# A change to a kernel

A Trainium2 kernel in raw Bass. Each change is traced through the code before it is run; then its result is given, and at the end why.

## The inputs

From the reference program:

~~~python
kernel_name = 'mk_hybrid_d1_jaxref_r4_a5b6dc'
~~~

The reference program's inputs, by name, type and shape:

~~~text
L0_attn_a_x: float32 [8, 512, 256]
L0_attn_a_w_qkv: float32 [256, 768]
L0_attn_a_q_scale: float32 [16]
L0_attn_a_k_scale: float32 [16]
L0_attn_a_w_proj: float32 [256, 256]
L0_attn_a_b_proj: float32 [256]
L0_attn_b_W_in: float32 [256, 1024]
L0_attn_b_K_conv: float32 [4, 1, 512]
L0_attn_b_b_conv: float32 [512]
L0_attn_b_W_x: float32 [256, 96]
L0_attn_b_W_dt: float32 [64, 512]
L0_attn_b_b_dt: float32 [512]
L0_attn_b_A_log: float32 [512, 16]
L0_attn_b_D: float32 [512]
L0_attn_b_W_out: float32 [512, 256]
L0_attn_b_b_out: float32 [256]
L0_ffn_W1: float32 [1024, 256]
L0_ffn_b1: float32 [1024]
L0_ffn_W2: float32 [256, 1024]
L0_ffn_b2: float32 [256]
~~~

## The kernel

This version passes the check below. Parts that the changes do not touch are left out, as marked.

~~~python
import numpy as np
import concourse.bass as bass
from concourse import mybir
from contextlib import ExitStack
FP32 = mybir.dt.float32
FP16 = mybir.dt.float16
ALU = mybir.AluOpType
ACT = mybir.ActivationFunctionType
AX = mybir.AxisListType
BATCH, SEQ, DIM = 8, 512, 256
P = 128
TT = SEQ // P
KC = DIM // P
HEADS = 16
HD = DIM // HEADS
HALF = HD // 2
ROWS = 64
D_INNER = 512
DT = D_INNER // P
NS = 16
RANK = 64
XD = RANK + 2 * NS
FF = 1024
FC = FF // P
CONV = 4
PAD = (CONV - 1) // 2
LN_EPS = 1e-5
RMS_EPS = 1e-6
EXP_LN = "natural_log_exp_and_others"
Q_EPS = 1e-5
SHIFT = 3 * HD
GROUP = 4
PSLOTS = 8
QK_HIGH_AT = 6
ROPE_AT = 4
LAG = 2
HSLOTS = 3
LN_BOUND = 256.0
MAX_LOGIT_UNSHIFTED = 60.0
def hybrid_block(nc, t, out, cos_t, sin_t, bt_scratch):
    x_d, y_d = t["L0_attn_a_x"], out
    with ExitStack() as ctx:
        def sb(name, shape, dt=FP32):
            return ctx.enter_context(nc.sbuf_tensor(name, shape, dt))
        def sem(name):
            return ctx.enter_context(nc.semaphore(name))
# ... lines 47 to 87 left out
        vaug = sb("vaug", [P, TT, HEADS, 2 * HD])
# ... lines 89 to 107 left out
        prob = arena[:, :].rearrange("p (s k q) -> p s k q", s=PSLOTS, k=2)
        W = TT * SEQ
# ... lines 110 to 120 left out
        LN = {"a": (0, xn, xt_a, (0, 1)), "b": (1, on, xt_b, (4, 5))}
# ... lines 122 to 131 left out
        ps = ctx.enter_context(nc.psum_tensor("ps", [P, 8, SEQ], FP32))
# ... lines 133 to 135 left out
        def col(i, n=1):
            return sc[:, i:i + n]
        UNITS = 2 * HEADS
        NG = HEADS // GROUP
        PVS = UNITS // GROUP
        def unit(i):
            g, pair, j = i // (2 * GROUP), i // GROUP % 2, i % GROUP
            return g * GROUP + j, 2 * pair
        STATE_BANK = [4, 5, 7]
        Y_BANK = [4, 5, 7, 4]
        QK_BANK = [0, 1, 2, 3, 0, 1, 2, 3]
        V_BANK, QKV_BANK = [2, 2, 3, 3], [0, 1, 2, 3]
        WX_BANK, X_BANK, C_BANK, DT_BANK, RES_BANK = 4, [5, 6, 7, 4], 5, [6, 7, 4, 5], [6, 7, 6, 7]
        n_loads = [0]
        def stand_alone(eng):
            eng.sem_inc(s["waited"], 1)
        def qk_evac(j):
            dst = (qt, kt)[j // 4]
            return dst[:, (j % 4) * 2:(j % 4) * 2 + 2, :], psh[QK_BANK[j]].rearrange("p (a n) -> p a n", a=2)
        def tile_bank(bank, tt):
            return ps[:, bank + tt // 2, (tt % 2) * DIM:(tt % 2 + 1) * DIM]
        def heads_view(flat):
            return flat.rearrange("p (a h d) -> p a h d", a=2 * TT, d=HD)
# ... lines 159 to 171 left out
        def iterations(eng, pre, body):
            pre(0)
            body(0, True, False, True)
            with eng.Fori(1, BATCH - 1) as b:
                body(b, True, True, True)
            body(BATCH - 1, True, True, False)
            body(BATCH, False, True, False)
        def ln_set(kind, b):
            if kind == "attn":
                return "a", b if isinstance(b, int) and b < 2 else b * 2 - 2
            if kind == "ffn2":
                return "a", BATCH + b - 1 if isinstance(b, int) and b >= BATCH - 1 else b * 2 + 1
            return "b", b * 2 if kind == "ffn1" else b * 2 + 1
        @block.sync
        def _(sp):
# ... lines 187 to 222 left out
            def load_b_row(m, n):
                if n >= 2:
                    sp.wait_ge(s["dbu"], m * NS + n - 1)
                    stand_alone(sp)
                sp.dma_start(bbc[:, n % 2, :], bt_scratch[n, :].partition_broadcast(P)).then_inc(s[("bload0", "bload1")[n % 2]], 16)
            def load_x(b):
                sp.dma_start(xa[:, :, :], x_d[b].rearrange("(a p) n -> p a n", p=P)).then_inc(s["ld_x"], 16)
            def body(b, has_a, has_m, has_next):
                if has_m:
                    for n in range(2, NS):
# ... lines 233 to 254 left out
        def _(pool):
# ... lines 256 to 258 left out
            for m in (identf, identh):
                nc.gpsimd.affine_select(out=m[:, :], in_=m[:, :], compare_op=ALU.not_equal, fill=1.0,
                                        base=0, pattern=[[-1, P]], channel_multiplier=1).then_inc(s["setup_p"], 1)
            nc.gpsimd.memset(vaug[:, :, :, HD:2 * HD], 1.0).then_inc(s["setup_p"], 1)
            nc.gpsimd.memset(ones8[:, :], 1.0).then_inc(s["setup_p"], 1)
            nc.gpsimd.memset(decay[:, :, :, 0:1], 0.0).then_inc(s["setup_p"], 1)
            nc.gpsimd.memset(yo[:, 0, 0:1], 0.0).then_inc(s["store"], 16)
            def add_bias(dst, bias, kind, b, done):
                st, i = ln_set(kind, b)
                pool.wait_ge(s["xn_" + st], i + 1)
                nc.gpsimd.tensor_tensor(dst[:, :, :], dst[:, :, :],
                                        bias[:, :].unsqueeze(1).to_broadcast([P, TT, DIM]),
                                        ALU.add).then_inc(s[done], 1)
# ... lines 272 to 292 left out
            def pre(b):
                add_bias(xa, bproj, "attn", b, "bias_proj")
                q_k_rotated(b)
            def body(b, has_a, has_m, has_next):
                if has_m:
                    pool.wait_ge(s["du"], b * DT)
# ... lines 299 to 326 left out
        def _(act):
# ... lines 328 to 331 left out
            def ln_scale(kind, b):
                st, i = ln_set(kind, b)
                w = LN[st][0]
                act.wait_ge(s["mv_" + st], i + 1)
                nc.scalar.activation(lnv[:, w, :], mv[:, w, :, 1], ACT.Ln, bias=col(EPS_LN)).then_inc(s["lnv_" + st], 1)
                act.wait_ge(s["lnv_" + st], i + 1)
                nc.scalar.activation(rstd[:, w, :], lnv[:, w, :], ACT.Exp, scale=-0.5).then_inc(s["rstd_" + st], 1)
            def ln_high(kind, b):
                st, i = ln_set(kind, b)
                _, _, xt, (bank, _) = LN[st]
                act.wait_ge(s["xt_" + st], i + 1)
                nc.scalar.activation(xt[:, 0, :, :], ps[:, bank:bank + 2, :], ACT.Copy).then_inc(s["hi_" + st], 1)
            def hidden_chunk(which, i, f):
                bank = (None, 6, 2)[which] + f % 2
                act.wait_ge(s[f"up{which}"], i * FC + f + 1)
                if f >= 4:
                    act.wait_ge(s[f"hlo{which}"], i * FC + f - 3)
                nc.scalar.activation(hid[:, f % 4, :], ps[:, bank, :], ACT.Relu,
                                     bias=b1[:, f:f + 1], scale=col(S_H)).then_inc(s[f"hid{which}"], 1)
                nc.scalar.activation(h_hi[:, f, :], ps[:, bank, :], ACT.Relu,
                                     bias=b1[:, f:f + 1], scale=col(S_H)).then_inc(s[f"hhi{which}"], 1)
            def qkv_out(b, tt):
                q4 = qk.rearrange("p (a b) n -> p a b n", a=2)
                s4 = sq.rearrange("p (a b n) -> p a b n", a=2, b=TT)
                act.wait_ge(s["qkv"], b * TT + tt + 1)
                pq = ps[:, QKV_BANK[tt], :].rearrange("p (a n) -> p a n", a=2)
                nc.scalar.activation(q4[:, :, tt, :], pq, ACT.Copy, scale=col(A_QKV)).then_inc(s["qkev"], 1)
                nc.scalar.activation(s4[:, :, tt, :], pq, ACT.Square, scale=col(A_QKV)).then_inc(s["msq_sq"], 1)
            def rms_scale(b):
                act.wait_ge(s["msq_red"], b + 1)
                nc.scalar.activation(msq[:, :], msq[:, :], ACT.Ln, bias=col(EPS_RMS), scale=1.0 / HD).then_inc(s["msq_ln"], 1)
                act.wait_ge(s["msq_ln"], b + 1)
                nc.scalar.activation(rms[:, :], msq[:, :], ACT.Exp, scale=-0.5).then_inc(s["msq_rs"], 1)
            def qk_high(b):
                act.wait_ge(s["roped"], b + 1)
                for a in range(2):
                    step = 2 - a
                    src = rot[:, a * TT * DIM:(a + 1) * TT * DIM].rearrange("p (h d) -> p h d", d=HD)
                    for c in range(2):
                        o = c * step * HD
                        nc.scalar.activation(qka[:, a, :, o:o + HD], src, ACT.Copy).then_inc(s["qhi"], 1)
            def qk_even(b):
                for j in range(0, 8, 2):
                    act.wait_ge(s["qktp"], b * 8 + j + 1)
                    nc.scalar.activation(*qk_evac(j), ACT.Copy).then_inc(s["qkta"], 1)
            def pre(b):
                ln_scale("attn", b)
                ln_high("attn", b)
                for tt in range(TT):
                    qkv_out(b, tt)
                rms_scale(b)
                qk_high(b)
                qk_even(b)
            def x_out(b, d):
                act.wait_ge(s["xin"], b * DT + d + 1)
                nc.scalar.activation(xs[:, d, :], ps[:, X_BANK[d], :], ACT.Copy, scale=col(A_IN)).then_inc(s["xcp"], 1)
            def softplus_exp(b, d):
                act.wait_ge(s["zc"], b * DT + d + 1)
                nc.scalar.activation(zs[:, d, :], zs[:, d, :], ACT.Exp).then_inc(s["ez"], 1)
            def softplus_ln(b):
                for d in range(DT):
                    act.wait_ge(s["ez"], b * DT + d + 1)
                    nc.scalar.activation(zs[:, d, :], zs[:, d, :], ACT.Ln, bias=1.0).then_inc(s["lz"], 1)
            def res_out(b, d):
                act.wait_ge(s["res"], b * DT + d + 1)
                nc.scalar.activation(sres[:, d, :], ps[:, RES_BANK[d], :], ACT.Copy, scale=col(A_IN)).then_inc(s["rescp"], 1)
            def body(b, has_a, has_m, has_next):
                def decays(m, n):
                    if n == 0:
                        act.wait_ge(s["delta"], (m + 1) * DT)
                    if n >= 2:
                        act.wait_ge(s["scan"], m * NS + n - 1)
                    for d in range(DT):
                        ins = nc.scalar.activation(decay[:, n % 2, d, 1:SEQ], delta[:, d, 1:SEQ], ACT.Exp,
                                                   scale=aneg[:, d, n:n + 1])
                    ins.then_inc(s["decay"], 1)
                def numerators(i):
                    act.wait_ge(s["score"], b * UNITS + i + 1)
                    if i >= PSLOTS:
                        act.wait_ge(s["pv"], b * PVS + (i - PSLOTS) // GROUP + 1)
                    bank = 2 * (i % 2)
                    nc.scalar.activation(prob[:, i % PSLOTS, :, :], ps[:, bank:bank + 2, :], ACT.Exp,
                                         scale=col(LOGIT)).then_inc(s["prob"], 1)
                for n in range(1, NS + LAG):
                    if has_m and n + 1 < NS:
# ... lines 417 to 424 left out
                if has_a:
# ... lines 426 to 429 left out
                    for f in range(FC):
# ... lines 431 to 434 left out
                        if has_m and f == 6:
                            ln_scale("ffn2", b)
                        if has_next and f == 7:
                            qkv_out(b + 1, 0)
                        hidden_chunk(1, b, f)
                    if has_next:
                        for tt in range(1, TT):
                            qkv_out(b + 1, tt)
# ... lines 443 to 448 left out
                for f in range(FC):
                    if has_a and f == 2:
                        ln_high("scan", b)
                    if has_next and f == 3:
                        rms_scale(b + 1)
                    if has_a and f == 3:
                        act.wait_ge(s["xdp"], b + 1)
                        if has_m:
                            act.wait_ge(s["bstore"], 16 * b)
                        nc.scalar.activation(xdbl[:, :], ps[0:XD, WX_BANK, :], ACT.Copy, scale=sc[0:XD, A_X:A_X + 1]).then_inc(s["xdev"], 1)
                    if has_a and f in (3, 4):
                        x_out(b, 2 * (f - 3))
                        x_out(b, 2 * (f - 3) + 1)
                    if has_next and f == QK_HIGH_AT:
                        qk_high(b + 1)
                    if has_a and f in (6, 7):
                        softplus_exp(b, 2 * (f - 6))
                        softplus_exp(b, 2 * (f - 6) + 1)
                    if has_a and f == 7:
                        softplus_ln(b)
                    if has_m:
                        hidden_chunk(2, b - 1, f)
                if has_a:
                    for d in range(DT):
                        act.wait_ge(s["conv"], b * DT + d + 1)
                        nc.scalar.activation(u[:, d, :], u[:, d, :], ACT.Silu, bias=bconv[:, d:d + 1]).then_inc(s["uu"], 1)
                    res_out(b, 0)
                    res_out(b, 1)
                    nc.scalar.preload_act_table_set(EXP_LN)
                    decays(b, 0)
                    res_out(b, 2)
                    res_out(b, 3)
                    decays(b, 1)
                if has_next:
                    qk_even(b + 1)
            iterations(act, pre, body)
        @block.vector
        def _(dve):
# ... lines 487 to 490 left out
            def link(ins):
                k[0] += 1
                ins.then_inc(s["setup_ev"], 1)
                dve.wait_ge(s["setup_ev"], k[0])
# ... lines 495 to 506 left out
            link(v.tensor_scalar(reddiag[:, 0:8], identf[0:8, 0:8], red[:, 0:1], None, ALU.mult))
            v.tensor_scalar(reddiag[:, 8:16], identf[0:8, 0:8], red[:, 1:2], None, ALU.mult).then_inc(s["setup_v"], 1)
            dve.wait_ge(s["setup_r"], 2)
            link(v.tensor_copy(col(0, 3), ps[:, 1, 0:3]))
# ... lines 511 to 539 left out
            dve.wait_ge(s["setup_a"], 1)
            v.tensor_scalar(aneg[:, :, :], aneg[:, :, :], -1.0, None, ALU.mult).then_inc(s["setup_v"], 1)
            for f in range(8):
                dve.wait_ge(s["setup_t"], f + 1)
# ... lines 544 to 551 left out
            def guard(b):
# ... lines 553 to 557 left out
                dve.wait_ge(s["guard_m"], (b + 1) * n)
                v.tensor_scalar(qka[:, 0, :, SHIFT], rowmax[:, :], -1.0, None, ALU.mult).then_inc(s["guard_h"], 1)
                dve.wait_ge(s["guard_h"], b + 1)
                v.scalar_tensor_tensor(qka[:, 0, :, SHIFT + 1], rowmax[:, :], -1.0, qka[:, 0, :, SHIFT],
# ... lines 562 to 565 left out
            def ln_stats(kind, b, src):
                st, i = ln_set(kind, b)
                w = LN[st][0]
                for tt in range(TT):
                    ins = v.bn_stats(bnst[:, w, tt, :], src[:, tt, :])
                ins.then_inc(s["stats_" + st], 1)
                dve.wait_ge(s["stats_" + st], i + 1)
                stand_alone(dve)
                for tt in range(TT):
                    ins = v.bn_aggr(mv[:, w, tt, :], bnst[:, w, tt, :])
                ins.then_inc(s["mv_" + st], 1)
            def ln_norm(kind, b, src):
                st, i = ln_set(kind, b)
                w, rows, _, _ = LN[st]
                dve.wait_ge(s["rstd_" + st], i + 1)
                for tt in range(TT):
                    ins = v.tensor_scalar(rows[:, tt, :], src[:, tt, :], mv[:, w, tt, 0:1], rstd[:, w, tt:tt + 1],
                                          ALU.subtract, ALU.mult)
                ins.then_inc(s["xn_" + st], 1)
            def ln_low(kind, b):
                st, i = ln_set(kind, b)
                _, _, xt, (bank, _) = LN[st]
                dve.wait_ge(s["hi_" + st], i + 1)
                v.tensor_tensor(xt[:, 1, :, :], ps[:, bank:bank + 2, :], xt[:, 0, :, :], ALU.subtract).then_inc(s["lo_" + st], 1)
            def hidden_low(which, i, f):
                dve.wait_ge(s[f"hhi{which}"], i * FC + f + 1)
                v.tensor_tensor(h_lo[:, f, :], hid[:, f % 4, :], h_hi[:, f, :], ALU.subtract).then_inc(s[f"hlo{which}"], 1)
            def ffn_out(which, i, rows, bias):
                dve.wait_ge(s[f"down{which}"], i + which)
                dve.wait_ge(s[bias], i + 1)
                for tt in range(TT):
                    v.scalar_tensor_tensor(rows[:, tt, :], tile_bank((None, 4, 0)[which], tt), col(INV_S), rows[:, tt, :],
                                           ALU.mult, ALU.add).then_inc(s[f"fout{which}"], 1)
            def scan_step(m, n):
                dve.wait_ge(s["decay"], m * NS + n + 1)
                dve.wait_ge(s["dbu"], m * NS + n + 1)
                flat = hst[:, n % HSLOTS, :, :].rearrange("p d t -> p (d t)")
                v.tensor_tensor_scan(flat, decay[:, n % 2, :, :].rearrange("p d t -> p (d t)"), flat, 0.0,
                                     ALU.mult, ALU.add).then_inc(s["scan"], 1)
            def acc_step(m, n):
                for tt in range(TT):
                    dve.wait_ge(s["htp"], (m * NS + n) * TT + tt + 1)
                    src = ps[:, STATE_BANK[(n * TT + tt) % 3], :]
                    if n == 0:
                        ins = v.tensor_scalar(acc[:, tt, :], src, ctok[:, tt, n:n + 1], None, ALU.mult)
                    else:
                        ins = v.scalar_tensor_tensor(acc[:, tt, :], src, ctok[:, tt, n:n + 1], acc[:, tt, :],
                                                     ALU.mult, ALU.add)
                    ins.then_inc(s["accd"], 1)
            def group_out(b, g):
                dve.wait_ge(s["pv"], b * PVS + 2 * g + 2)
                if g >= 1:
                    dve.wait_ge(s["otp"], b * NG + g)
                v.tensor_copy(ot, ps[:, 6, :]).then_inc(s["oev"], 1)
            def group_norm(b, g):
                dve.wait_ge(s["otp"], b * NG + g + 1)
                o4 = ps[:, 6, :].rearrange("p (t j r) -> p t j r", t=TT, j=GROUP)
                v.reciprocal(rden[:, :, :], o4[:, :, :, HD]).then_inc(s["rden"], 1)
                dve.wait_ge(s["rden"], b * NG + g + 1)
                v.tensor_tensor(on[:, :, g * GROUP * HD:(g + 1) * GROUP * HD].rearrange("p t (j d) -> p t j d", j=GROUP),
                                o4[:, :, :, 0:HD], rden[:, :, :].unsqueeze(3).to_broadcast([P, TT, GROUP, HD]),
                                ALU.mult).then_inc(s["on"], 1)
            def values_out(b):
                for tt in range(TT):
                    dve.wait_ge(s["qkv_v"], b * TT + tt // 2 * 2 + 2)
                    v.tensor_scalar(vaug[:, tt, :, 0:HD], tile_bank(V_BANK[0], tt).rearrange("p (h d) -> p h d", d=HD),
                                    col(A_QKV), None, ALU.mult).then_inc(s["vev"], 1)
            def mean_squares(b):
                dve.wait_ge(s["msq_sq"], (b + 1) * TT)
                v.tensor_reduce(msq[:, :], sq.rearrange("p (a d) -> p a d", d=HD), AX.X, ALU.add).then_inc(s["msq_red"], 1)
            def rope_cos(b):
                dve.wait_ge(s["qn"], b + 1)
                v.tensor_tensor(heads_view(sq), heads_view(qn),
                                ropec[:, :, :, :].rearrange("p a b d -> p (a b) d").unsqueeze(2)
                                .to_broadcast([P, 2 * TT, HEADS, HD]), ALU.mult).then_inc(s["ropea"], 1)
            def qk_low(b):
                dve.wait_ge(s["qhi"], 4 * (b + 1))
                for a in range(2):
                    o = (1 + a) * HD
                    src = rot[:, a * TT * DIM:(a + 1) * TT * DIM].rearrange("p (h d) -> p h d", d=HD)
                    v.tensor_tensor(qka[:, a, :, o:o + HD], src, qka[:, a, :, 0:HD], ALU.subtract).then_inc(s["qlo"], 1)
            def qk_odd(b, which):
                for j in which:
                    dve.wait_ge(s["qktp"], b * 8 + j + 1)
                    v.tensor_copy(*qk_evac(j)).then_inc(s["qktv"], 1)
            def qk_guard(b):
                with dve.If(need_max == 1):
                    guard(b)
                with dve.Else():
                    dve.sem_inc(s["waited"], 1)
            def pre(b):
                dve.wait_ge(s["ld_x"], 16 * (b + 1))
                ln_stats("attn", b, xa)
                ln_norm("attn", b, xa)
                ln_low("attn", b)
                values_out(b)
                mean_squares(b)
                rope_cos(b)
                qk_low(b)
                qk_odd(b, (1, 3, 5, 7))
                qk_guard(b)
            def conv_tile(b, d):
                dve.wait_ge(s["xcp"], b * DT + d + 1)
                v.tensor_scalar(u[:, d, :], xs[:, d, :], kconv[:, d, PAD:PAD + 1], None, ALU.mult).then_inc(s["conv1"], 1)
                others = [j for j in range(CONV) if j != PAD]
                for i, j in enumerate(others):
                    dve.wait_ge(s["conv1"], (b * DT + d) * len(others) + i + 1)
                    o = j - PAD
                    to, frm = slice(max(0, -o), SEQ - max(0, o)), slice(max(0, o), SEQ + min(0, o))
                    v.scalar_tensor_tensor(u[:, d, to], xs[:, d, frm], kconv[:, d, j:j + 1], u[:, d, to], ALU.mult,
                                           ALU.add).then_inc(s["conv1"] if i + 1 < len(others) else s["conv"], 1)
            def body(b, has_a, has_m, has_next):
                m = b - 1
                for n in range(NS + 1 + LAG):
                    k = n - LAG
                    if has_m and 0 < n < NS:
                        scan_step(m, n)
                    if has_a and k > GROUP and k % GROUP == 1:
                        group_out(b, k // GROUP - 1)
                    if has_m and 0 < n <= NS:
                        acc_step(m, n - 1)
                    if has_a and k > GROUP and k % GROUP == 2:
                        group_norm(b, k // GROUP - 1)
                    if has_m and n == NS + 1:
                        for d in range(DT):
                            dve.wait_ge(s["ytp"], m * DT + d + 1)
                            v.scalar_tensor_tensor(ybuf[:, d, :], u[:, d, :], dskip[:, d:d + 1], ps[:, Y_BANK[d], :],
                                                   ALU.mult, ALU.add).then_inc(s["yskip"], 1)
                if has_a:
                    group_out(b, NG - 1)
# ... lines 696 to 712 left out
                if has_a:
                    ln_low("ffn1", b)
                    for f in range(FC):
                        if has_next and f == 1:
                            dve.wait_ge(s["ld_x"], 16 * (b + 2))
                            ln_stats("attn", b + 1, xa)
                        if has_next and f == 3:
                            ln_norm("attn", b + 1, xa)
                        if has_next and f == 4:
                            ln_low("attn", b + 1)
                        if has_m and f == 5:
                            ln_stats("ffn2", b, yo)
                        if has_next and f == 6:
                            values_out(b + 1)
                        if has_m and f == 7:
# ... lines 728 to 731 left out
                    ln_stats("scan", b, xb)
                else:
                    ln_stats("ffn2", b, yo)
                    ln_norm("ffn2", b, yo)
                if has_m:
                    ln_low("ffn2", b)
                if has_a:
                    ln_norm("scan", b, xb)
                for f in range(FC):
                    if has_a and f == 2:
                        ln_low("scan", b)
                    if has_next and f == 2:
                        mean_squares(b + 1)
                    if has_a and 3 <= f < 3 + DT:
                        conv_tile(b, f - 3)
                    if has_next and f == ROPE_AT:
                        rope_cos(b + 1)
                    if has_a and f == 5:
                        dve.wait_ge(s["ctp"], b + 1)
                        v.tensor_copy(ctok[:, :, :], ps[:, C_BANK, :].rearrange("p (t r) -> p t r", t=TT)[:, :, RANK + NS:XD]).then_inc(s["cev"], 1)
                    if has_a and f in (5, 6):
                        for d in range(2 * (f - 5), 2 * (f - 5) + 2):
                            dve.wait_ge(s["dtp"], b * DT + d + 1)
                            v.tensor_scalar(zs[:, d, :], ps[:, DT_BANK[d], :], bdt[:, d:d + 1], 30.0, ALU.add, ALU.min).then_inc(s["zc"], 1)
                    if has_a and f == 7:
                        for d in range(DT):
                            dve.wait_ge(s["lz"], b * DT + d + 1)
                            v.scalar_tensor_tensor(delta[:, d, :], ps[:, DT_BANK[d], :], bdt[:, d:d + 1], zs[:, d, :],
                                                   ALU.add, ALU.max).then_inc(s["delta"], 1)
                    if has_m:
                        hidden_low(2, m, f)
                if has_a:
                    for d in range(DT):
                        dve.wait_ge(s["delta"], b * DT + d + 1)
                        dve.wait_ge(s["uu"], b * DT + d + 1)
                        v.tensor_tensor(du[:, d, :], delta[:, d, :], u[:, d, :], ALU.mult).then_inc(s["du"], 1)
                if has_next:
                    qk_low(b + 1)
                if has_m:
                    ffn_out(2, m, yo, "bias_f2")
                if has_next:
                    qk_odd(b + 1, (1, 3))
                if has_a:
                    scan_step(b, 0)
                if has_next:
                    qk_odd(b + 1, (5, 7))
                    qk_guard(b + 1)
            iterations(dve, pre, body)
        @block.tensor
        def _(pe):
            mm, tp = nc.tensor.matmul, nc.tensor.transpose
            pe.wait_ge(s["setup_p"], 7)
            pe.wait_ge(s["setup_v"], 1)
            tp(ps[0:8, 0, 0:P], sc[:, 0:8], identf[:, :]).then_inc(s["setup_r"], 1)
            pe.wait_ge(s["setup_v"], 2)
            mm(ps[:, 1, 0:16], ones8[:, :], reddiag[:, :], start=True, stop=True).then_inc(s["setup_r"], 1)
            pe.wait_ge(s["setup_v"], 3)
            for f in range(4):
# ... lines 790 to 800 left out
            def q_or_k_transposes(j):
                bank = QK_BANK[j]
                for e in range(2):
                    hp = (j % 4) * 2 + e
                    for tt in range(TT):
                        o = e * SEQ + tt * P
                        src = qka[:, j // 4, tt * HEADS + 2 * hp:tt * HEADS + 2 * hp + 2, :].rearrange("p h r -> p (h r)")
                        ins = tp(psh[bank][:, o:o + P], src, identh[:, :])
                return ins
# ... lines 810 to 822 left out
            def ln_transposes(kind, b):
                st, i = ln_set(kind, b)
                _, rows, _, banks = LN[st]
                pe.wait_ge(s["xn_" + st], i + 1)
                for c in range(KC):
                    for tt in range(TT):
                        ins = tp(ps[:, banks[c], tt * P:(tt + 1) * P], rows[:, tt, c * P:(c + 1) * P], identf[:, :])
                ins.then_inc(s["xt_" + st], 1)
            def ln_done(kind, b):
                st, i = ln_set(kind, b)
                pe.wait_ge(s["lo_" + st], i + 1)
            def ffn(which, i, kind, b, between):
                xt = LN[ln_set(kind, b)[0]][2]
                up_bank, out_bank = (None, (6, 4), (2, 0))[which]
                st, n = ln_set(kind, b)
                pe.wait_ge(s["hi_" + st], n + 1)
                def up(f):
                    if f >= 2:
                        pe.wait_ge(s[f"hhi{which}"], i * FC + f - 1)
                    for part in range(2):
                        if f == 0 and part == 1:
                            ln_done(kind, b)
                        for c in range(KC):
                            ins = mm(ps[:, up_bank + f % 2, :], w1t[:, c, f * P:(f + 1) * P], xt[:, part, c, :],
                                     start=(c + part == 0), stop=(c + part == KC))
                    ins.then_inc(s[f"up{which}"], 1)
                def down(f):
                    pe.wait_ge(s[f"hlo{which}"], i * FC + f + 1)
                    for tt in range(TT):
                        for part, h in enumerate((h_hi, h_lo)):
                            ins = mm(tile_bank(out_bank, tt), h[:, f, tt * P:(tt + 1) * P], w2t[:, f, :],
                                     start=(f == 0 and part == 0 and tt % 2 == 0),
                                     stop=(f == FC - 1 and part == 1 and tt % 2 == 1), skip_group_check=True)
                    return ins
                for f in range(FC + 2):
# ... lines 858 to 861 left out
                    if f >= 2:
                        ins = down(f - 2)
                ins.then_inc(s[f"down{which}"], 1)
            def split_mm(dst, xt, w_hi, w_lo, w_is_lhs, xs, ws):
                n = 0
                for c in range(KC):
                    for part, wp in ((0, w_hi), (0, w_lo), (1, w_hi)):
                        xo, wo_ = xt[:, part, c, xs], wp[:, c, ws]
                        a, bb = (wo_, xo) if w_is_lhs else (xo, wo_)
                        ins = mm(dst, a, bb, start=(n == 0), stop=(n == 3 * KC - 1))
                        n += 1
                return ins
            def v_tiles(b):
                ln_done("attn", b)
                for tt in range(TT):
                    split_mm(tile_bank(V_BANK[0], tt), xt_a, wqkv_hi, wqkv_lo, False, slice(tt * P, (tt + 1) * P),
                             slice(2 * DIM, 3 * DIM)).then_inc(s["qkv_v"], 1)
            def qk_tile(b, tt):
                if tt >= 2:
                    pe.wait_ge(s["vev"], b * TT + 2 * (tt - 1))
                split_mm(ps[:, QKV_BANK[tt], :], xt_a, wqkv_hi, wqkv_lo, False, slice(tt * P, (tt + 1) * P),
                         slice(0, 2 * DIM)).then_inc(s["qkv"], 1)
            def qk_transposes(b):
                pe.wait_ge(s["qlo"], 2 * (b + 1))
                pe.wait_ge(s["shifts"], 2 * (b + 1))
                for j in range(8):
                    if j >= 4:
                        pe.wait_ge(s["qkta"] if j % 2 == 0 else s["qktv"], b * 4 + (j - 4) // 2 + 1)
                    q_or_k_transposes(j).then_inc(s["qktp"], 1)
                pe.wait_ge(s["qkta"], 4 * (b + 1))
# ... lines 892 to 896 left out
            def pre(b):
                ln_transposes("attn", b)
                v_tiles(b)
                for tt in range(TT):
                    qk_tile(b, tt)
                qk_transposes(b)
            def body(b, has_a, has_m, has_next):
                m = b - 1
                def scores(i):
                    h, k0 = unit(i)
                    r, hp = (h % 2) * ROWS, h // 2
                    if i >= 2:
                        pe.wait_ge(s["prob"], b * UNITS + i - 1)
                    for kk in range(2):
                        ins = mm(ps[:, 2 * (i % 2) + kk, :], kt[r:r + ROWS, hp, (k0 + kk) * P:(k0 + kk + 1) * P],
                                 qt[r:r + ROWS, hp, :], start=True, stop=True)
                    ins.then_inc(s["score"], 1)
                def values(k):
                    g, pair = k // 2, k % 2
                    if has_m and k == 0:
                        pe.wait_ge(s["rescp"], b * DT)
                    pe.wait_ge(s["prob"], b * UNITS + GROUP * (k + 1))
                    if pair == 0 and g >= 1:
                        pe.wait_ge(s["on"], b * NG + g)
                    for kk in range(2):
                        for j in range(GROUP):
                            kc = 2 * pair + kk
                            ins = mm(ps[32 * j:32 * j + 32, 6, :], vaug[:, kc, g * GROUP + j, :],
                                     prob[:, (k * GROUP + j) % PSLOTS, kk, :], start=(kc == 0), stop=(kc == TT - 1))
                    ins.then_inc(s["pv"], 1)
                def out_rows(g):
                    pe.wait_ge(s["oev"], b * NG + g + 1)
                    for tt in range(TT):
                        ins = tp(ps[:, 6, tt * P:(tt + 1) * P], ot[:, tt * P:(tt + 1) * P], identf[:, :])
                    ins.then_inc(s["otp"], 1)
                def states(n, tiles):
                    if n == 0:
                        pe.wait_ge(s["delta"], b * DT)
                        pe.wait_ge(s["cev"], b)
                    pe.wait_ge(s["scan"], m * NS + n + 1)
                    for tt in tiles:
                        j = n * TT + tt
                        if j == 2:
                            pe.wait_ge(s["rescp"], b * DT)
                        if j >= 3:
                            pe.wait_ge(s["accd"], m * NS * TT + j - 2)
                        for d in range(DT):
                            ins = tp(ps[:, STATE_BANK[j % 3], d * P:(d + 1) * P], hst[:, n % HSLOTS, d, tt * P:(tt + 1) * P], identf[:, :])
                        ins.then_inc(s["htp"], 1)
                def y_transposes(tiles):
                    pe.wait_ge(s["accd"], b * NS * TT)
                    for d in tiles:
                        if d >= 3:
                            pe.wait_ge(s["yskip"], m * DT + d - 2)
                        for tt in range(TT):
                            ins = tp(ps[:, Y_BANK[d], tt * P:(tt + 1) * P], acc[:, tt, d * P:(d + 1) * P], identf[:, :])
                        ins.then_inc(s["ytp"], 1)
                def w_out(tt):
                    if tt == 0:
                        pe.wait_ge(s["y"], b * DT)
                    for d in range(DT):
                        ins = mm(tile_bank(2, tt), ybuf[:, d, tt * P:(tt + 1) * P], wout[:, d, :],
                                 start=(d == 0), stop=(d == DT - 1))
                    ins.then_inc(s["wo"], 1)
                for n in range(NS + 1 + LAG):
                    k = n - LAG
                    if has_m and n == NS + 1:
                        y_transposes((0, 1))
                    if has_a and 0 <= k < NS:
                        scores(2 * k)
                    if has_m and n < NS:
                        states(n, (0, 1))
                    if has_a and 0 <= k < NS:
                        scores(2 * k + 1)
                    if has_a and 0 <= k < NS and k % GROUP == GROUP - 1:
                        values(2 * (k // GROUP))
                    if has_a and k > 0 and k % GROUP == 0:
                        values(2 * (k // GROUP) - 1)
                    if has_m and n < NS:
                        states(n, (2, 3))
                    if has_m and n == NS + 1:
                        y_transposes((2, 3))
                    if has_a and k > GROUP and k % GROUP == 1:
                        out_rows(k // GROUP - 1)
                if has_a:
                    out_rows(NG - 1)
                    pe.wait_ge(s["on"], (b + 1) * NG)
                    if has_m:
                        pe.wait_ge(s["yskip"], b * DT)
                    for c in range(KC):
                        for tt in range(TT):
                            ins = tp(ps[:, 4 + c, tt * P:(tt + 1) * P], on[:, tt, c * P:(c + 1) * P], identf[:, :])
                    ins.then_inc(s["ontp"], 1)
                    if has_m:
                        w_out(0)
                    pe.wait_ge(s["ocev"], b + 1)
                    for tt in range(TT):
                        for c in range(KC):
                            ins = mm(tile_bank(6, tt), oc[:, c, tt * P:(tt + 1) * P], wproj[:, c, :],
                                     start=(c == 0), stop=(c == KC - 1))
                        ins.then_inc(s["proj"], 1)
                if has_m:
                    for tt in range(1 if has_a else 0, TT):
                        w_out(tt)
                if has_a:
                    ln_transposes("ffn1", b)
                    qkv = {4: [lambda: ln_transposes("attn", b + 1)], 6: [lambda: v_tiles(b + 1)],
                           7: [lambda: qk_tile(b + 1, 0)], 8: [lambda: qk_tile(b + 1, 1)],
                           9: [lambda: qk_tile(b + 1, 2)]}
                    ffn(1, b, "ffn1", b, qkv if has_next else {})
                    if has_next:
                        qk_tile(b + 1, 3)
                if has_m:
                    if has_next:
                        pe.wait_ge(s["msq_sq"], (b + 1) * TT + 2)
                    ln_transposes("ffn2", b)
                if has_m and has_next:
                    pe.wait_ge(s["msq_sq"], (b + 2) * TT)
                every = slice(0, SEQ)
                def w_x():
                    ln_done("scan", b)
                    split_mm(ps[0:XD, WX_BANK, :], xt_b, wx_hi, wx_lo, True, every, slice(0, XD)).then_inc(s["xdp"], 1)
                def w_in_x(d):
                    if X_BANK[d] == WX_BANK:
                        pe.wait_ge(s["xdev"], b + 1)
                    split_mm(ps[:, X_BANK[d], :], xt_b, win_hi, win_lo, True, every,
                             slice(d * P, (d + 1) * P)).then_inc(s["xin"], 1)
                def w_in_res(d):
                    if d < 2:
                        pe.wait_ge(s["delta"], b * DT + d + 1)
                    else:
                        pe.wait_ge(s["rescp"], b * DT + d - 1)
                    split_mm(ps[:, RES_BANK[d], :], xt_b, win_hi, win_lo, True, every,
                             slice(D_INNER + d * P, D_INNER + (d + 1) * P)).then_inc(s["res"], 1)
                def c_rows():
                    pe.wait_ge(s["xcp"], b * DT + 1)
                    for tt in range(TT):
                        ins = tp(ps[:, C_BANK, tt * P:tt * P + XD], xdbl[:, tt * P:(tt + 1) * P], identf[0:XD, 0:XD])
                    ins.then_inc(s["ctp"], 1)
                def w_dt(d):
                    if d < DT - 1:
                        pe.wait_ge(s["xcp"], b * DT + d + 2)
                    else:
                        pe.wait_ge(s["cev"], b + 1)
                    mm(ps[:, DT_BANK[d], :], wdt[:, d * P:(d + 1) * P], xdbl[0:RANK, :], start=True,
                       stop=True).then_inc(s["dtp"], 1)
# ... lines 1043 to 1060 left out
_INS = ['L0_attn_a_x', 'L0_attn_a_w_qkv', 'L0_attn_a_q_scale', 'L0_attn_a_k_scale', 'L0_attn_a_w_proj',
# ... lines 1062 to 1064 left out
def rope_tables():
    import numpy as _np
    freqs = (1.0 / _np.float32(2500) ** (_np.arange(HALF, dtype=_np.float32) / HALF)).astype(_np.float32)
    angle = _np.outer(_np.arange(SEQ, dtype=_np.float32), freqs).astype(_np.float32).astype(_np.float64)
    cos, sin = _np.cos(angle), _np.sin(angle)
    return (_np.concatenate([cos, cos], 1).astype(_np.float32), _np.concatenate([-sin, sin], 1).astype(_np.float32))
def kernel(**inputs):
# ... lines 1072 to 1076 left out
    for name in _INS:
        a = _np.ascontiguousarray(inputs[name])
        arrays["in_" + name] = a
        aps[name] = nc.dram_tensor("in_" + name, a.shape, mybir.dt.from_np(a.dtype), kind="ExternalInput").ap()
    tables = []
    for name, a in zip(("rope_cos", "rope_sin"), rope_tables()):
        arrays[name] = a
        tables.append(nc.dram_tensor(name, a.shape, mybir.dt.from_np(a.dtype), kind="ExternalInput").ap())
    bt = nc.dram_tensor("b_rows", (NS, SEQ), FP32, kind="Internal").ap()
    out = nc.dram_tensor("out_0", (BATCH, SEQ, DIM), FP32, kind="ExternalOutput").ap()
# ... lines 1087 to 1090 left out
~~~

## The check

Each version is built for the chip and then run in the instruction-level simulator with its race detector on. The run must end, and the outputs must be finite and agree with the reference within bounds. A version can fail by a data race, a semaphore race, a deadlock, NaN or inf, wrong values, a read of memory that it has not written, or a refusal by the build. The simulator fills memory that was never written with NaN and refuses most reads of bytes that still belong to an earlier tile.

## Change 1, to the kernel above

~~~diff
--- before.py
+++ after.py
@@ -32,7 +32,7 @@
 GROUP = 4
 PSLOTS = 8
 QK_HIGH_AT = 6
-ROPE_AT = 4
+ROPE_AT = 5
 LAG = 2
 HSLOTS = 3
 LN_BOUND = 256.0
@@ -459,13 +459,13 @@
                     if has_a and f in (3, 4):
                         x_out(b, 2 * (f - 3))
                         x_out(b, 2 * (f - 3) + 1)
-                    if has_next and f == QK_HIGH_AT:
-                        qk_high(b + 1)
                     if has_a and f in (6, 7):
                         softplus_exp(b, 2 * (f - 6))
                         softplus_exp(b, 2 * (f - 6) + 1)
                     if has_a and f == 7:
                         softplus_ln(b)
+                    if has_next and f == QK_HIGH_AT:
+                        qk_high(b + 1)
                     if has_m:
                         hidden_chunk(2, b - 1, f)
                 if has_a:
@@ -644,8 +644,8 @@
                     o = (1 + a) * HD
                     src = rot[:, a * TT * DIM:(a + 1) * TT * DIM].rearrange("p (h d) -> p h d", d=HD)
                     v.tensor_tensor(qka[:, a, :, o:o + HD], src, qka[:, a, :, 0:HD], ALU.subtract).then_inc(s["qlo"], 1)
-            def qk_odd(b, which):
-                for j in which:
+            def qk_odd(b):
+                for j in range(1, 8, 2):
                     dve.wait_ge(s["qktp"], b * 8 + j + 1)
                     v.tensor_copy(*qk_evac(j)).then_inc(s["qktv"], 1)
             def qk_guard(b):
@@ -662,7 +662,7 @@
                 mean_squares(b)
                 rope_cos(b)
                 qk_low(b)
-                qk_odd(b, (1, 3, 5, 7))
+                qk_odd(b)
                 qk_guard(b)
             def conv_tile(b, d):
                 dve.wait_ge(s["xcp"], b * DT + d + 1)
@@ -680,10 +680,10 @@
                     k = n - LAG
                     if has_m and 0 < n < NS:
                         scan_step(m, n)
+                    if has_m and 0 < n <= NS:
+                        acc_step(m, n - 1)
                     if has_a and k > GROUP and k % GROUP == 1:
                         group_out(b, k // GROUP - 1)
-                    if has_m and 0 < n <= NS:
-                        acc_step(m, n - 1)
                     if has_a and k > GROUP and k % GROUP == 2:
                         group_norm(b, k // GROUP - 1)
                     if has_m and n == NS + 1:
@@ -742,10 +742,10 @@
                         ln_low("scan", b)
                     if has_next and f == 2:
                         mean_squares(b + 1)
-                    if has_a and 3 <= f < 3 + DT:
-                        conv_tile(b, f - 3)
                     if has_next and f == ROPE_AT:
                         rope_cos(b + 1)
+                    if has_a and f in (3, 4):
+                        conv_tile(b, f - 3)
                     if has_a and f == 5:
                         dve.wait_ge(s["ctp"], b + 1)
                         v.tensor_copy(ctok[:, :, :], ps[:, C_BANK, :].rearrange("p (t r) -> p t r", t=TT)[:, :, RANK + NS:XD]).then_inc(s["cev"], 1)
@@ -753,6 +753,8 @@
                         for d in range(2 * (f - 5), 2 * (f - 5) + 2):
                             dve.wait_ge(s["dtp"], b * DT + d + 1)
                             v.tensor_scalar(zs[:, d, :], ps[:, DT_BANK[d], :], bdt[:, d:d + 1], 30.0, ALU.add, ALU.min).then_inc(s["zc"], 1)
+                    if has_a and f in (5, 6):
+                        conv_tile(b, f - 3)
                     if has_a and f == 7:
                         for d in range(DT):
                             dve.wait_ge(s["lz"], b * DT + d + 1)
@@ -769,12 +771,10 @@
                     qk_low(b + 1)
                 if has_m:
                     ffn_out(2, m, yo, "bias_f2")
-                if has_next:
-                    qk_odd(b + 1, (1, 3))
                 if has_a:
                     scan_step(b, 0)
                 if has_next:
-                    qk_odd(b + 1, (5, 7))
+                    qk_odd(b + 1)
                     qk_guard(b + 1)
             iterations(dve, pre, body)
         @block.tensor
@@ -911,19 +911,20 @@
                         ins = mm(ps[:, 2 * (i % 2) + kk, :], kt[r:r + ROWS, hp, (k0 + kk) * P:(k0 + kk + 1) * P],
                                  qt[r:r + ROWS, hp, :], start=True, stop=True)
                     ins.then_inc(s["score"], 1)
-                def values(k):
+                def values(k, kk):
                     g, pair = k // 2, k % 2
-                    if has_m and k == 0:
+                    kc = 2 * pair + kk
+                    if has_m and kc == 0 and g == 0:
                         pe.wait_ge(s["rescp"], b * DT)
-                    pe.wait_ge(s["prob"], b * UNITS + GROUP * (k + 1))
-                    if pair == 0 and g >= 1:
+                    if kc == 0 and g >= 1:
                         pe.wait_ge(s["on"], b * NG + g)
-                    for kk in range(2):
-                        for j in range(GROUP):
-                            kc = 2 * pair + kk
-                            ins = mm(ps[32 * j:32 * j + 32, 6, :], vaug[:, kc, g * GROUP + j, :],
-                                     prob[:, (k * GROUP + j) % PSLOTS, kk, :], start=(kc == 0), stop=(kc == TT - 1))
-                    ins.then_inc(s["pv"], 1)
+                    if kk == 0:
+                        pe.wait_ge(s["prob"], b * UNITS + GROUP * (k + 1))
+                    for j in range(GROUP):
+                        ins = mm(ps[32 * j:32 * j + 32, 6, :], vaug[:, kc, g * GROUP + j, :],
+                                 prob[:, (k * GROUP + j) % PSLOTS, kk, :], start=(kc == 0), stop=(kc == TT - 1))
+                    if kk == 1:
+                        ins.then_inc(s["pv"], 1)
                 def out_rows(g):
                     pe.wait_ge(s["oev"], b * NG + g + 1)
                     for tt in range(TT):
@@ -960,26 +961,36 @@
                     ins.then_inc(s["wo"], 1)
                 for n in range(NS + 1 + LAG):
                     k = n - LAG
+                    pv = None
+                    if has_a and 0 <= k < NS and k % GROUP == GROUP - 1:
+                        pv = 2 * (k // GROUP)
+                    if has_a and k > 0 and k % GROUP == 0:
+                        pv = 2 * (k // GROUP) - 1
                     if has_m and n == NS + 1:
                         y_transposes((0, 1))
                     if has_a and 0 <= k < NS:
                         scores(2 * k)
                     if has_m and n < NS:
                         states(n, (0, 1))
+                    if has_a and k > GROUP and k % GROUP == 2:
+                        out_rows(k // GROUP - 1)
+                    if has_m and n == NS + 1:
+                        y_transposes((2, 3))
+                    if pv is not None:
+                        values(pv, 0)
                     if has_a and 0 <= k < NS:
                         scores(2 * k + 1)
-                    if has_a and 0 <= k < NS and k % GROUP == GROUP - 1:
-                        values(2 * (k // GROUP))
-                    if has_a and k > 0 and k % GROUP == 0:
-                        values(2 * (k // GROUP) - 1)
                     if has_m and n < NS:
                         states(n, (2, 3))
-                    if has_m and n == NS + 1:
-                        y_transposes((2, 3))
-                    if has_a and k > GROUP and k % GROUP == 1:
-                        out_rows(k // GROUP - 1)
+                    if pv is not None:
+                        values(pv, 1)
+                if has_m:
+                    w_out(0)
                 if has_a:
                     out_rows(NG - 1)
+                if has_m:
+                    w_out(1)
+                if has_a:
                     pe.wait_ge(s["on"], (b + 1) * NG)
                     if has_m:
                         pe.wait_ge(s["yskip"], b * DT)
@@ -987,8 +998,9 @@
                         for tt in range(TT):
                             ins = tp(ps[:, 4 + c, tt * P:(tt + 1) * P], on[:, tt, c * P:(c + 1) * P], identf[:, :])
                     ins.then_inc(s["ontp"], 1)
-                    if has_m:
-                        w_out(0)
+                if has_m:
+                    w_out(2)
+                if has_a:
                     pe.wait_ge(s["ocev"], b + 1)
                     for tt in range(TT):
                         for c in range(KC):
@@ -996,8 +1008,7 @@
                                      start=(c == 0), stop=(c == KC - 1))
                         ins.then_inc(s["proj"], 1)
                 if has_m:
-                    for tt in range(1 if has_a else 0, TT):
-                        w_out(tt)
+                    w_out(3)
                 if has_a:
                     ln_transposes("ffn1", b)
                     qkv = {4: [lambda: ln_transposes("attn", b + 1)], 6: [lambda: v_tiles(b + 1)],
~~~

### Trace

1. Hunks in diff order.
 - `ROPE_AT` 4 to 5: DVE `rope_cos(b+1)`, buffer `sq`, semaphores `qn`, `ropea`.
 - ACT: `qk_high` goes after the softplus calls (`qka`, `zs`; `roped`, `zc`, `ez`, `lz`).
 - DVE: `qk_odd` becomes one call after `scan_step(b, 0)` (`qktp`, `qktv`, banks 1 and 3).
 - DVE: `acc_step` goes ahead of `group_out` (`htp`, `accd`, `pv`, `oev`).
 - DVE: `conv_tile` 2 and 3 go after the `zs` work (`u`, `conv1`, `conv`).
 - PE: `values` is split by `kk` (bank 6); `out_rows` moves from k%4==1 to k%4==2; `y_transposes((2, 3))` goes earlier.
 - PE: `w_out(0..3)` is spread over the attention tail (banks 2 and 3; `y`, `wo`).

2. Does rope at f=5 close a cycle with ACT?
 - ACT f=6 first runs `softplus_exp` 0 and 1, which wait for `zc` b*4+1 and b*4+2. DVE gives these at f=5, after `rope_cos`. `rope_cos` waits for `qn`, from Pool, which needs the rms scale that ACT issued at f=3.
 - ACT then waits for `roped`, downstream of `ropea` at DVE f=5. DVE f=6 needs `dtp` and `hidden_low` 5, whose `hhi2` comes from ACT f=5.
 - ACT f=7 waits for `zc` 3 and 4, incremented at DVE f=6 before `hidden_low(2, m, 6)`. `lz` is waited for at DVE f=7, after `hidden_low` 6, whose ACT chunk follows `qk_high` at f=6. Every edge points backward in time.
 - `q_k_rotated` is left out. The printed waits show no cycle, and `mean_squares` at f=2 still reads `sq` before `rope_cos` overwrites it, ordered through `msq_red`, rms and `qn`.

3. Are all conv tiles still covered? f=3 and 4 give d=0 and 1; f=5 and 6 give d=2 and 3. The old range 3..6 gave the same four. `conv1` rises by 3 per tile (the first multiply and two taps), and the last tap raises `conv`; tile order is kept, so the wait `(b*DT+d)*3+i+1` stays exact. `xcp` 3 and 4 come from ACT f=4. `uu` and `du` follow the loop. Closed.

4. Can the later `qk_odd` deadlock?
 - PE transpose j=5 waits for `qktv` b*4+1, which now follows `scan_step(b, 0)`. That scan needs `decay` for n=0 and `dbu` for n=0.
 - ACT issues `decays(b, 0)` ahead of `qk_even(b + 1)`. Its earlier `res_out` calls need `res`; PE j=4 already waits for `qkta`, raised only after all four `res_out`, so the residual matmuls must precede j=4 in the passing code.
 - `dbu` needs `du`, raised by DVE before the scan. Pool's lines are left out, but nothing printed makes its first product depend on transpose 5 or later.
 - Banks: j=5 overwrites bank 1 only after evacuation 1, j=7 bank 3 after evacuation 3. The order 1,3,5,7 keeps the counts.

5. `values` split, with numbers.
 - k=3 gives pv=0, k=4 pv=1, k=7 pv=2, k=8 pv=3, k=15 pv=6, k=16 pv=7. The two conditions never meet.
 - At k=3, `values(0, 0)` waits for `prob` 4, units already scored. At k=4, `values(1, 0)` waits for `prob` 8; unit 7 was scored at k=3, so moving ahead of `scores(9)` is harmless. At k=16, `prob` 32 needs unit 31, scored at k=15.
 - ACT unit 8 waits for `pv` 1, raised by `values(0, 1)` at k=3; unit 16 needs `pv` 3, from k=7.
 - `kk == 1` has no `prob` wait, but the same queue passed it at `kk == 0`. `pv` rises once per pair, on the last matmul; the Trainium skill states that matmuls complete in program order.

6. Does bank 6 keep its accumulation? Between kc=0 and kc=3 the intervening writes are scores (banks 0 to 3) and states (4, 5, 7). `start=(kc == 0)` clears the bits of the bank in the written quadrant only, by the Trainium skill's PSUM page, and each j owns a quadrant. `out_rows(0)` is at k=6, after `values(1, 1)` at k=4 and before `values(2, 0)` at k=7. The latter waits for `on` b*4+1, so group_norm's read is over. For g=0 with `has_m`, the `rescp` wait stays.

7. Does moving `out_rows` meet DVE's reordered steps?
 - g=0: DVE n=7 runs scan 7, acc 6, then `group_out(0)` on `pv` 2 (PE n=6). Acc 6 needs tiles from PE n=6.
 - PE n=8 does `states(8, (0, 1))`: `scan` 9 and `accd` 30 and 31 come from scan 8 and acc 7 at DVE n=8, both before `group_norm(0)`. Then `out_rows(0)` finds `oev` and raises `otp`, releasing `group_norm(0)`.
 - Last in-loop trip: k=14, n=16, g=2, works alike. Group 3 stays after the loop. `ot` is rewritten only after `otp` for the previous group.

8. Earlier `y_transposes((2, 3))` at n=17: `accd` b*64 is met by acc 15 at DVE n=16. d=2 goes to bank 7. d=3 reuses bank 4 and waits for `yskip` m*4+1, which DVE performs at n=17 after `ytp` 1. DVE has nothing blocking beforehand: `group_norm(2)` was released at PE n=16.

9. Does `w_out(0)` ahead of `out_rows(3)` block?
 - It waits for `y` b*4. The four `yskip` operations precede `group_out(NG - 1)` on DVE and need only `ytp`, all issued at n=17. Pool's `y` lines are left out; Pool cannot read PSUM, and no printed Pool dependency comes from `otp` or `on`.
 - Banks 2 and 3 last held scores 31. `values(7, 0)` waited for `prob` b*32+32, so ACT's reads are done.
 - `w_out(1)` finishes bank 2 sooner than before; `w_out(2)` and `w_out(3)` fill bank 3 in order, so `wo` counts keep their meaning. The evacuation waits are left out; the old code issued tiles 2 and 3 back to back.
 - Each of the four calls occurs once. With `has_a` false, they run 0,1,2,3 as before; with `has_m` false, none run.

10. Other buffers: transposes of `on` into banks 4 and 5 still wait for `on` and `yskip`; proj in 6 and 7 follows that same wait. Accumulating `acc` across steps is ordered by `accd` then `htp`. The operand shapes and engines are unchanged.

11. No fault was found. The riskiest new access is `w_out(0)` writing bank 2 at the end of the attention loop; `pe.wait_ge(s["prob"], b * UNITS + GROUP * (k + 1))` in `values(7, 0)` closes it, and the `y` wait depends on `yskip` steps that come before group 3. The remaining doubt lies in the omitted Pool and evacuation lines. The forecast is a pass.

Verdict before the run: it passes the check (chance of passing: 86 in 100).

### Result

The version passed the check.

## Why change 1 passed

A near version deadlocked:

~~~text
DeadlockException: Deadlock detected!
simulate(): machine quiescent with 31 timeline(s) still parked — deadlock:
  core 0 I-1050: parked on SemWait { wait: SyncWait { sync_type: semaphore, id: 153, ant_name: Some("s_score"), wait_mode: sem_ge_reg, wait_value: None, wait_reg: Some("Activation_tmp_1047") }, receive_overhead_ns: 4 }
  core 0 I-150: parked on SemWait { wait: SyncWait { sync_type: semaphore, id: 161, ant_name: Some("s_dbu"), wait_mode: sem_ge_reg, wait_value: None, wait_reg: Some("SP_tmp_147") }, receive_overhead_ns: 0 }
[cut]
~~~

From that version to this one:

~~~diff
--- before.py
+++ after.py
@@ -681,8 +681,8 @@
                     if has_m and 0 < n < NS:
                         scan_step(m, n)
+                    if has_m and 0 < n <= NS:
+                        acc_step(m, n - 1)
                     if has_a and k > GROUP and k % GROUP == 1:
                         group_out(b, k // GROUP - 1)
-                    if has_m and 0 < n <= NS:
-                        acc_step(m, n - 1)
                     if has_a and k > GROUP and k % GROUP == 2:
                         group_norm(b, k // GROUP - 1)
@@ -973,4 +973,6 @@
                     if has_m and n < NS:
                         states(n, (0, 1))
+                    if has_a and k > GROUP and k % GROUP == 2:
+                        out_rows(k // GROUP - 1)
                     if has_m and n == NS + 1:
                         y_transposes((2, 3))
@@ -983,6 +985,4 @@
                     if pv is not None:
                         values(pv, 1)
-                    if has_a and k > GROUP and k % GROUP == 1:
-                        out_rows(k // GROUP - 1)
                 if has_m:
                     w_out(0)
~~~

The tight place is the attention loop once `has_m` holds. This change puts `values(pv, 1)` after `states(n, (2, 3))`. At PE n=6, k=4, tile j=27 waits for `accd` j-2=25, counted within the item. Count 25 is `acc_step(m, 6)`, tt=0, which DVE runs at n=7. `pv` 2 rises only after those states, in `values(1, 1)`.

`acc_step(m, n - 1)` now stands before `group_out(b, k // GROUP - 1)`. DVE therefore raises `accd` 25 before it waits for `pv` 2.

In the near version `group_out(0)` came first. DVE waited for `pv` 2, PE for `accd` 25, and neither could move. The message shows Activation parked on `s_score` and SP on `s_dbu`. These are likely downstream: PE never reaches the next scores, and the scans stop. The shown message prints neither the PE nor the DVE wait. The original kernel had the same DVE order, but it ran `values(2 * (k // GROUP) - 1)` before `states(n, (2, 3))`, so `pv` did not depend on the later `accd`.

The `out_rows` move does not break this cycle; the new DVE order without it was not run. The rule, from the code: a wait may not stand ahead of the increment that its own producer needs.

On a chip. No chip run of this version is shown, and a pass in the simulator leaves that open.

The trace in hindsight. The forecast was right. Step 7 decided it: "DVE n=7 runs scan 7, acc 6, then `group_out(0)` on `pv` 2" is the order that keeps the loop alive. It did not name the danger: `states(6, (2, 3))` needs `accd` 25 before `values(1, 1)` can raise `pv` 2. Step 11 ranked `w_out(0)` as riskiest instead; the near run points to the `pv` and `accd` pair. Steps 2, 4 and 9 rested partly on left-out Pool or evacuation lines; the pass settles those doubts for the simulator only.

To carry over. When an increment moves behind further waits on one in-order engine, follow each of those waits to the other engine and check that its increment comes before that engine's wait for the moved one, with tile numbers from a middle trip.
